# A change to a kernel

A Trainium2 kernel in raw Bass. Each change is traced through the code before it is run; then its result is given, and at the end why.

## The inputs

From the reference program:

~~~python
kernel_name = 'mk_adaln_d1_jaxref_r8_d6f58e'
~~~

The reference program's inputs, by name, type and shape:

~~~text
L0_attn_x: float32 [4, 512, 128]
L0_attn_w_qkv: float32 [384, 128]
L0_attn_b_qkv: float32 [384]
L0_attn_w_out: float32 [128, 128]
L0_attn_b_out: float32 [128]
L0_attn_q_gamma: float32 [16, 8]
L0_attn_k_gamma: float32 [16, 8]
L0_ffn_w_gate: float32 [352, 128]
L0_ffn_w_up: float32 [352, 128]
L0_ffn_w_down: float32 [128, 352]
L0_c: float32 [4, 128]
L0_wmod: float32 [128, 768]
~~~

## The kernel

This version passes the check below. Parts that the changes do not touch are left out, as marked.

~~~python
from contextlib import ExitStack
import numpy as np
import concourse.bass as bass
from concourse import mybir
F32 = mybir.dt.float32
BF16 = mybir.dt.bfloat16
I32 = mybir.dt.int32
ALU = mybir.AluOpType
ACT = mybir.ActivationFunctionType
AX = mybir.AxisListType
P = 128
QB = 16
LN_EPS = 1e-5
# ... lines 14 to 20 left out
LN1_STATS, LN1_RSTD, LN1_APPLY, X_TURN, X_MODULATE = 0, 1, 2, 3, 4
PROJECT = (5, 13)
# ... lines 23 to 33 stand in the diff
W_SCALE, W_ROUND, W_TURN, W_COPY = (25, 27, 29), (26, 28, 30), (8, 10, 12), (9, 11, 13)
def rope_tables(length, heads, dim):
    half = dim // 2
    inv = (1.0 / ROPE_THETA ** (np.arange(half, dtype=np.float32) / half)).astype(np.float32)
# ... lines 38 to 43 left out
def adaln_block(nc, x_in, w_qkv, b_qkv, w_out, b_out, q_gamma, k_gamma, w_gate, w_up, w_down, c_in, w_mod, out):
    B, L, C = x_in.shape
    H, D = q_gamma.shape
    I = w_gate.shape[0]
    T = L // P
    G = H // 4
    U = G * T
    NI = (I + P - 1) // P
# ... lines 52 to 57 stand in the diff
    MAX_ROW = SLOTS * D
    CONSTS = 7
    SCALE = 1.0 / float(np.sqrt(np.float32(D)))
    assert C == P and H * D == P and L == 512 and I % (2 * QB) == 0
    ctx = ExitStack()
    with ctx:
        def sb(name, shape, dt=F32):
            return ctx.enter_context(nc.sbuf_tensor(name, shape, dt))
        def psum(name, shape, dt=F32):
            return ctx.enter_context(nc.psum_tensor(name, shape, dt))
        def sem(name):
            return ctx.enter_context(nc.semaphore(name))
# ... lines 70 to 80 left out
        parts_dram = nc.dram_tensor("parts_scratch", (2, 3, D, H, L), BF16, kind="Internal").ap()
        x_sb = sb("x_sb", [P, B, T, C])
# ... lines 83 to 102 left out
        modb = sb("modb", [P, B, 4, C])
# ... lines 104 to 109 left out
        mv = sb("mv", [P, 2, T, 2])
        lnv = sb("lnv", [P, 2, T])
        rstd = sb("rstd", [P, 2, T])
# ... lines 113 to 121 left out
        q_stack = sb("q_stack", [K_ROWS, 2, H, L], BF16)
        k_stack = sb("k_stack", [K_ROWS, 2, H, L], BF16)
        v_sb = sb("v_sb", [P, 2, T * H, 32])
        probs = sb("probs", [P, 4, 2, L])
        oT = sb("oT", [P, L])
        den = sb("den", [P, T * 4])
        o_tok = sb("o_tok", [P, T, C])
# ... lines 129 to 135 stand in the diff
        h2 = n2[:, :, :].rearrange("p t c -> p (t c)")
        amax = sb("amax", [P, WQ // QB])
# ... lines 138 to 143 left out
        xq = h2
        xqT = sb("xqT", [P, L])
# ... lines 146 to 153 left out
        hq = sb("hq", [P, NI * P])
        hqT = sb("hqT", [P, NI, P])
        ffn_out = sb("ffn_out", [P, C])
        sc = psum("scores", [P, 2, 2, L])
        ps_o = psum("ps_o", [P, L])
        ps_p = psum("ps_p", [P, L])
        ps_t = psum("ps_t", [P, L])
# ... lines 161 to 177 left out
        s_ln2_stats, s_ln2_rstd = sem("ln2_stats_ready"), sem("ln2_rstd_ready")
# ... lines 179 to 182 left out
        s_t_full, s_t_free = sem("tail_bank_full"), sem("tail_bank_free")
# ... lines 184 to 193 left out
        s_pv = sem("pv_done")
        s_ot = sem("o_copied")
        s_xr = sem("residual_base_ready")
        s_x2 = sem("x2_ready")
        s_h2 = sem("h2_ready")
        s_qa = sem("quant_scaled")
        s_qb = sem("quant_rounded")
        s_sig_e, s_sig_c, s_sig = sem("sigmoid_exp_done"), sem("sigmoid_capped"), sem("sigmoid_done")
        s_hid = sem("hidden_ready")
        s_mx_full, s_mx_free = sem("max_scores_full"), sem("max_scores_free")
# ... lines 204 to 210 stand in the diff
        def parts_done(p, s, i=2):
            return 3 * (2 * p + s) + i + 1
# ... lines 213 to 216 left out
        def p_bank(p, i):
            if p == 0 and i in (K_USE, KSS_USE):
                return ps_o
            return ps_f if p == 0 and i == V_USE else ps_p
        def project_at(p, s):
# ... lines 222 to 266 stand in the diff
            return 3 + q_order[key]
        block = ctx.enter_context(nc.Block())
        @block.sync
        def _(sp):
            sp.dma_start(x_sb[:, 0], x_in[0].rearrange("(t p) c -> p t c", p=P)).then_inc(s_x[0], 16)
            sp.dma_start(ident[:, :], ident_dram).then_inc(s_w, 16)
            sp.dma_start(w_rows[:, 0:3, :], w_qkv.rearrange("(i p) c -> p i c", p=C)).then_inc(s_w, 16)
            sp.dma_start(w_rows[:, 3, :], w_out).then_inc(s_w, 16)
            sp.dma_start(cT[:, :], c_in.rearrange("b c -> c b"), allow_slow_non_contiguous=True).then_inc(s_small, 16)
            sp.dma_start(wmod, w_mod).then_inc(s_small, 16)
            sp.dma_start(bias_qk[:, :], b_qkv[0:2 * C].rearrange("(i c) -> c i", c=C),
                         allow_slow_non_contiguous=True).then_inc(s_tables, 16)
            sp.dma_start(cos[:, :], cos_dram).then_inc(s_tables, 16)
# ... lines 280 to 290 left out
            def load_ffn_weights():
# ... lines 292 to 294 left out
                for i, w in ((0, w_gate), (1, w_up)):
                    for n in range(NI):
                        rows = min(P, I - n * P)
                        at = (i * NI + n) * P
                        sp.dma_start(ffn_rows[0:rows, at:at + C], w[n * P:n * P + rows, :]).then_inc(s_fw, 16)
                sp.dma_start(ffn_rows[:, 2 * NI * P:2 * NI * P + I], w_down).then_inc(s_fw, 16)
            def store_parts(p, s):
# ... lines 302 to 312 left out
                src = parts_dram[s].rearrange("a d h n -> a d (h n)")
                for first, count, q_part in ((0, 3, 0), (3, 2, 1), (5, 1, 2)):
                    rows = stack[first * D:(first + count) * D, par].rearrange("r h n -> r (h n)")
                    if s:
                        sp.dma_start(rows, src[0:count].rearrange("a d m -> (a d) m")).then_inc(s_stack[par], 16)
                    else:
                        same = src[q_part].unsqueeze(0).broadcast_to([count, D, H * L])
                        sp.dma_start(rows, same).then_inc(s_stack[par], 16)
            def max_rows(b):
                sp.wait_ge(s_mx_parts, b + 1)
                for i in range(3):
                    row = q_stack[MAX_ROW + i:MAX_ROW + i + 1, b % 2].rearrange("o h (t n) -> o (h t) n", t=T)
# ... lines 325 to 331 stand in the diff
                    unsafe = sp.value_load(flag[0:1, 0:1], min_val=0, max_val=1)
                if 0 <= b < B:
                    with sp.If(unsafe > 0):
                        max_rows(b)
                for tick in range(2 * U):
                    for s in range(2):
                        if b + 1 < B and tick == project_at(b + 1, s) + PARTS:
# ... lines 339 to 350 stand in the diff
                if use:
                    pe.wait_ge(free, use)
# ... lines 353 to 360 left out
            pe.matmul(ps_p[:, B:2 * B], wmod[:, C:2 * C], sil[:, :], start=True, stop=True).then_inc(s_p_full, 1)
# ... lines 362 to 366 left out
            def ffn_weights(i):
                pe.wait_ge(s_qb, i + 1)
                bank(s_f_full, s_f_free, i)
                for n in range(NI):
                    at = (i * NI + n) * P
# ... lines 372 to 394 left out
            def values(p):
                if p:
                    pe.wait_ge(s_rms_read, 2 * p + 2)
                for t in range(T):
                    ins = pe.matmul(p_bank(p, V_USE)[:, t * P:(t + 1) * P], hT[:, t * P:(t + 1) * P], w_T[:, 2, :],
# ... lines 400 to 414 stand in the diff
                if b:
                    pe.wait_ge(s_exp, 2 * U * b)
                for h in range(H):
                    if H * b + h:
                        pe.wait_ge(s_mx_free, H * b + h)
                    for t in range(T):
                        ins = pe.matmul(sc[:, t // 2, t % 2, :], q_stack[0:MAX_ROW, b % 2, h, t * P:(t + 1) * P],
                                        k_stack[0:MAX_ROW, b % 2, h, :], start=True, stop=True)
                    ins.then_inc(s_mx_full, 1)
                pe.wait_ge(s_mx_free, H * (b + 1))
# ... lines 425 to 465 stand in the diff
                psum_bank, _, free, _, need = ffn_bank(f, key, t)
                if need:
# ... lines 468 to 475 stand in the diff
            def hq_turn(f, t):
                pe.wait_ge(s_qb, quant(f, t) + 1)
                out_bank = ffn_use(f, "h", t)
                for n in range(NI):
                    ins = pe.transpose(out_bank[:, n * P:(n + 1) * P], hq[:, n * P:(n + 1) * P], ident[:, :])
                ins.then_inc(s_f_full, 1)
            def down(f, t):
                pe.wait_ge(s_f_free, ffn_bank(f, "h", t)[3] + 1)
                out_bank = ffn_use(f, "d", t)
                for n in range(NI):
                    ins = pe.matmul(out_bank[:, 0:C], hqT[:, n, :], wd_T[:, n, :], start=(n == 0), stop=(n == NI - 1))
                ins.then_inc(s_f_full, 1)
            for b in range(-1, B + 2):
# ... lines 489 to 496 left out
                for tick in range(2 * U):
                    u, second = divmod(tick, 2)
                    if 0 <= b < B:
                        if not second and u + 1 < U:
                            scores(b, u + 1, 0)
# ... lines 502 to 510 stand in the diff
                        for s in range(2):
                            if tick == project_at(b + 1, s):
# ... lines 513 to 516 left out
                            values(b + 1)
                    if b == 0 and tick in MOD_ROWS:
# ... lines 519 to 541 stand in the diff
            def link(ins):
                nonlocal steps
                steps += 1
                ins.then_inc(s_act, 1)
                act.wait_ge(s_act, steps)
            act.preload_act_table_set("natural_log_exp_and_others")
            act.wait_ge(s_small, 32)
            act.activation(sil_e[:, :], cT[:, :], ACT.Exp, scale=-1.0).then_inc(s_sil_e, 1)
# ... lines 550 to 560 stand in the diff
                               scale=1.0 / D).then_inc(s_rms_read, 1)
                act.wait_ge(s_rms_read, 2 * p + s + 1)
                act.activation(rms_inv[:, s, :], rms_inv[:, s, :], ACT.Exp, scale=-0.5).then_inc(s_rms, 1)
            def softmax_exp(b, u, j):
                n = 2 * (U * b + u) + j
                act.wait_ge(s_sc, n + 1)
                if n >= 4:
                    act.wait_ge(s_pv, n // 2 - 1)
                act.activation(probs[:, n % 4], sc[:, j], ACT.Exp).then_inc(s_exp, 1)
            def copy_gate_up(f, t, half):
                psum_bank, full, free, n, _ = ffn_bank(f, f"g{half}", t)
                act.wait_ge(full, n + 1)
                if T * f + t >= 2 and half == 0:
                    act.wait_ge(s_hid, T * f + t - 1)
                act.activation(gu[:, t % 2, :, half * IH:(half + 1) * IH],
                               psum_bank[:, 0:2 * IH].rearrange("p (a n) -> p a n", a=2), ACT.Copy).then_inc(free, 1)
                if half:
                    act.wait_ge(free, n + 1)
                    act.activation(sig[:, t % 2], gu[:, t % 2, 0, :], ACT.Exp, scale=-1.0).then_inc(s_sig_e, 1)
            def sigmoid(f, t):
                act.wait_ge(s_sig_c, T * f + t + 1)
                link(act.activation(sig[:, t % 2], sig[:, t % 2], ACT.Ln, bias=1.0))
                act.activation(sig[:, t % 2], sig[:, t % 2], ACT.Exp, scale=-1.0).then_inc(s_sig, 1)
            for b in range(-1, B + 2):
                for n in range(2) if 0 <= b < B else ():
                    softmax_exp(b, 0, n)
                for tick in range(2 * U):
                    if 0 <= b < B and tick + 2 < 2 * U:
                        softmax_exp(b, tick // 2 + 1, tick % 2)
                    if b + 1 < B:
                        if tick == LN1_RSTD:
                            norm_rstd(0, b + 1)
                        for s in range(2):
                            if tick == project_at(b + 1, s) + RMS:
# ... lines 595 to 609 stand in the diff
            def link(ins):
                nonlocal steps
                steps += 1
                ins.then_inc(s_dve, 1)
                dve.wait_ge(s_dve, steps)
            dve.memset(q_stack[:, 0].rearrange("p h n -> p (h n)").bitcast(F32), 0.0).then_inc(s_q0, 1)
# ... lines 616 to 619 left out
            dve.tensor_tensor(sil[:, :], cT[:, :], sil_e[:, :], ALU.mult).then_inc(s_sil, 1)
# ... lines 621 to 630 left out
            dve.tensor_copy(w_T[:, :, :].rearrange("p i c -> p (i c)"), ps_p[:, :]).then_inc(s_w_T, 1)
            dve.wait_ge(s_p_full, 2)
            dve.tensor_copy(shift_a[:, :], ps_p[:, 0:B])
            dve.tensor_scalar(scale_a[:, :], ps_p[:, B:2 * B], 1.0, None, ALU.add).then_inc(s_mod_a, 1)
            dve.wait_ge(s_mod_a, 1)
            def score_bound():
                dve.wait_ge(s_const, 16 * CONSTS)
                link(dve.tensor_tensor(gam_rows[0:1, 0, :], gam_rows[0:1, 0, :], gam_rows[0:1, 1, :], ALU.mult))
                link(dve.tensor_reduce(bound[0:1, 0:1], gam_rows[0:1, 0, :], AX.X, ALU.max, apply_absolute_value=True))
# ... lines 640 to 650 stand in the diff
                dve.wait_ge(s_ln1_rstd, p + 1)
                for t in range(T):
                    ins = dve.tensor_scalar(xn[:, t, :], x_sb[:, p, t, :], mv[:, 0, t, 0:1], rstd[:, 0, t:t + 1],
                                            ALU.subtract, ALU.mult)
                ins.then_inc(s_xn, 1)
            def x_modulate(p):
                dve.wait_ge(s_p_full, p_use(p, XT_USE) + 1)
                dve.tensor_scalar(hT[:, :], ps_p[:, :], scale_a[:, p:p + 1], shift_a[:, p:p + 1],
                                  ALU.mult, ALU.add).then_inc(s_hT, 1)
# ... lines 660 to 672 left out
            def normalise(p, s):
# ... lines 674 to 676 left out
                if p and 2 * p + s > 2:
                    last = (p, 0) if s else (p - 1, 1)
# ... lines 679 to 684 left out
                ins = dve.tensor_tensor(rest[:, :], normed, parts[:, s, 0, :], ALU.subtract)
# ... lines 686 to 693 left out
            def values(p):
# ... lines 695 to 701 left out
                for t in range(T):
                    ins = dve.tensor_tensor(v_sb[:, p % 2, t * H:(t + 1) * H, 0:D],
# ... lines 704 to 720 left out
            def quant_scale(src, blocks, count):
                slot = count % 2
                if count >= 2:
                    dve.wait_ge(s_qb, count - 1)
                n = blocks * QB
                s3 = src.rearrange("p (b k) -> p b k", k=QB)
                wide = lambda a: a.unsqueeze(2).broadcast_to([P, blocks, QB])
                link(dve.tensor_reduce(amax[:, 0:blocks], s3, AX.X, ALU.max, apply_absolute_value=True))
                dve.tensor_scalar(bscale[:, slot, 0:blocks], amax[:, 0:blocks], 1.0 / 6.0, 1e-12, ALU.mult, ALU.max)
                link(dve.tensor_scalar(bshrunk[:, 0:blocks], amax[:, 0:blocks], TIE_DOWN / 6.0, 1e-12 * TIE_DOWN,
                                       ALU.mult, ALU.max))
                link(dve.reciprocal(brecip[:, 0:blocks], bshrunk[:, 0:blocks]))
                link(dve.tensor_tensor(qn[:, slot, 0:n].rearrange("p (b k) -> p b k", k=QB), s3,
                                       wide(brecip[:, 0:blocks]), ALU.mult))
                link(dve.tensor_scalar(qm[:, slot, 0:n].bitcast(I32), qn[:, slot, 0:n].bitcast(I32), EXP_MASK, None,
                                       ALU.bitwise_and))
                dve.tensor_scalar(qm[:, slot, 0:n], qm[:, slot, 0:n], 1.0, HALF_STEP, ALU.max, ALU.mult).then_inc(s_qa, 1)
# ... lines 738 to 748 left out
            def row_maxima(b):
# ... lines 750 to 756 left out
                dve.tensor_copy(max_turned[:, :], sc[0:H * T, 0, 0, 0:P]).then_inc(s_mx_step, 1)
# ... lines 758 to 762 left out
                dve.wait_ge(s_mx_step, 4 * b + 3)
                dve.tensor_copy(max_parts[:, 1, :], max_rest[:, :]).then_inc(s_mx_step, 1)
# ... lines 765 to 804 stand in the diff
            def hidden(f, t):
                dve.wait_ge(s_sig, T * f + t + 1)
                link(dve.tensor_tensor(hid[:, :], gu[:, t % 2, 0, :], sig[:, t % 2], ALU.mult))
                dve.tensor_tensor(hid[:, :], gu[:, t % 2, 1, :], hid[:, :], ALU.mult).then_inc(s_hid, 1)
                dve.wait_ge(s_hid, T * f + t + 1)
                quant_scale(hid[:, :], NH, quant(f, t))
            def copy_hq(f, t):
                psum_bank, full, free, n, _ = ffn_bank(f, "h", t)
                dve.wait_ge(full, n + 1)
                dve.tensor_copy(hqT[:, :, :].rearrange("p n c -> p (n c)"), psum_bank[:, 0:NI * P]).then_inc(free, 1)
            def gate_out(f, t):
                psum_bank, full, free, n, _ = ffn_bank(f, "d", t)
                dve.wait_ge(full, n + 1)
                if T * f + t:
                    dve.wait_ge(s_y, T * f + t)
                dve.tensor_tensor(ffn_out[:, :], psum_bank[:, 0:C], modb[:, f, 3, :], ALU.mult).then_inc(free, 1)
            for b in range(-1, B + 2):
# ... lines 822 to 824 left out
                if 0 <= b < B:
# ... lines 826 to 851 stand in the diff
                            x_modulate(p)
# ... lines 853 to 863 left out
                    if b == 0 and tick in W_SCALE:
# ... lines 865 to 891 stand in the diff
            def link(ins):
                nonlocal steps
                steps += 1
                ins.then_inc(s_pool, 1)
                pool.wait_ge(s_pool, steps)
# ... lines 897 to 902 left out
            pool.memset(flat(k_stack[32:64, 0]), TWO_ONES).then_inc(s_clear, 1)
# ... lines 904 to 916 left out
            def square(p, s):
# ... lines 918 to 920 left out
                pool.tensor_tensor(rot_sq[:, s, :], rot[:, s, :], rot[:, s, :], ALU.mult).then_inc(s_sq, 1)
# ... lines 922 to 926 left out
            def residual_base(p):
                if p == 0:
                    pool.wait_ge(s_mod, 1)
# ... lines 930 to 940 stand in the diff
                    pool.wait_ge(s_qb, count)
                pool.wait_ge(s_qa, count + 1)
                link(pool.tensor_tensor(qr[:, 0:n], qn[:, slot, 0:n], qm[:, slot, 0:n], ALU.add))
                link(pool.tensor_tensor(qr[:, 0:n], qr[:, 0:n], qm[:, slot, 0:n], ALU.subtract))
                pool.tensor_tensor(dst.rearrange("p (b k) -> p b k", k=QB), qr[:, 0:n].rearrange("p (b k) -> p b k", k=QB),
                                   bscale[:, slot, 0:blocks].unsqueeze(2).broadcast_to([P, blocks, QB]),
                                   ALU.mult).then_inc(s_qb, 1)
# ... lines 948 to 969 stand in the diff
                                square(b + 1, s)
# ... lines 971 to 999 left out
~~~

## The check

Each version is built for the chip and then run in the instruction-level simulator with its race detector on. The run must end, and the outputs must be finite and agree with the reference within bounds. A version can fail by a data race, a semaphore race, a deadlock, NaN or inf, wrong values, a read of memory that it has not written, or a refusal by the build. The simulator fills memory that was never written with NaN and refuses most reads of bytes that still belong to an earlier tile. The race detector takes semaphore waits and drains, with what follows from them, as order. Queue order serves between TensorE's matmuls and transposes, except in the row-tile case below; on another engine it does not order a compute instruction's write after an earlier compute instruction's read, whatever the distance. It also counts as data races, when nothing orders them, two engines on one PSUM bank and 32-partition quadrant, reads included; two matmuls from different row tiles of one tiling mode into one bank and quadrant; and two Pool instructions in which different Q7 cores both read or both write the same 16 partitions, the cores being counted from each operand's start partition. A wait on an engine's compute instruction covers its earlier compute instructions. Most reads of SBUF or PSUM bytes last written under another tensor's name are refused, padding included.

## Change 1, to the kernel above

~~~diff
--- before.py
+++ after.py
@@ -23,11 +23,12 @@
 FIRST_PROJECT = (5, 6)
 TERMS, SQUARE, SUM_SQUARES, RMS, NORMALISE, SPLIT, PARTS = 1, 2, 5, 6, 7, 9, 10
 VALUES, FIRST_VALUES, BOUND = 21, 7, 9
-TAIL_COPY, TAIL_TURN, TAIL_DIVIDE = 0, 1, 2
-CHANNELS_TURN, CHANNELS_COPY, PROJECT_OUT, GATE_A, RESIDUAL = 3, 4, 5, 6, 7
-LN2_STATS, LN2_RSTD, LN2_APPLY = 8, 9, 10
-XQ_SCALE, XQ_ROUND, XQ_TURN, XQ_COPY = 13, 15, 19, 20
-TILE_FIRST, TILE_PITCH, LATE_PITCH = 21, 8, 4
+COPY, TURN, DIVIDE, C_TURN, C_COPY, PROJECT_OUT, GATE_A, RESIDUAL = range(8)
+LN2_STATS, LN2_RSTD, LN2_APPLY, XQ_SCALE, XQ_ROUND, XQ_TURN, XQ_COPY, FIRST, PITCH = range(8, 17)
+WHOLE = (0, 1, 2, 3, 4, 5, 6, 7, 8, 9, 10, 13, 15, 20, 20, 22, 8)
+BEFORE_LAST = (0, 1, 2, 3, 4, 5, 6, 7, 8, 9, 10, 13, 15, 19, 20, 21, 4)
+HALF_1 = (0, 1, 2, 3, 4, 5, 6, 7, 8, 9, 10, 11, 12, 15, 16, 17, 4)
+HALF_2 = (0, 1, 2, 3, 4, 5, 6, 7, 8, 9, 10, 11, 12, 15, 16, 17, 4)
 GATE_UP, GU_COPY, CAP, SIGMOID, HIDDEN, ROUND = (0, 2), (1, 3), 4, 5, 6, 8
 H_TURN, H_COPY, DOWN, GATE_B, ADD, STORE = 12, 13, 14, 15, 16, 17
 MOD_ROWS, CLEAR_SECOND, MOD_FINISH, BASE_0 = (1, 3, 5, 7), 8, 11, 16
@@ -52,6 +53,7 @@
     IH = I // 2
     IL = I - (NI - 1) * P
     NX, NH = C // QB, I // QB
+    X2S = 3
     SLOTS = 6
     K_ROWS = 96
     STACK_LOADS = 2 * 3
@@ -129,7 +131,7 @@
         xr = sb("xr", [P, 2, T, C])
         attn_out = sb("attn_out", [P, T, C])
         o_cT = attn_out[:, :, :].rearrange("p t c -> p (t c)")
-        x2 = sb("x2", [P, 2, T, C])
+        x2 = sb("x2", [P, X2S, T, C])
         mod_t1, mod_t2 = x2[:, 0], x2[:, 1]
         WQ = T * C
         n2 = sb("n2", [P, T, C])
@@ -204,7 +206,7 @@
         s_mx_step = sem("max_split_step")
         s_mx_turned, s_mx_parts, s_mx_stored = sem("max_turned"), sem("max_parts_ready"), sem("max_rows_stored")
         s_y = sem("y_ready")
-        s_out = [sem(f"output_stored_{i}") for i in range(2)]
+        s_out = [sem(f"output_stored_{i}") for i in range(X2S)]
         P0, T0, F0 = 2, B, 3
         XT_USE, Q_USE, QSS_USE, K_USE, KSS_USE, V_USE = range(6)
         FIRST_ORDER = (XT_USE, Q_USE, K_USE, V_USE, QSS_USE, KSS_USE)
@@ -222,45 +224,53 @@
             return (PROJECT if p else FIRST_PROJECT)[s]
         def values_at(p):
             return VALUES if p else FIRST_VALUES
-        def tile_at(f, t):
-            return TILE_FIRST + (TILE_PITCH if f < B - 2 else LATE_PITCH) * t
-        def following(b, tick):
-            return [(f, 2 * U * (b - 1 - f) + tick) for f in (b - 2, b - 1) if 0 <= f < B]
+        jobs = [(b, 0, T) for b in range(B - 1)] + [(B - 1, 0, T // 2), (B - 1, T // 2, T // 2)]
+        J = len(jobs)
+        stages = [WHOLE] * (B - 2) + [BEFORE_LAST, HALF_1, HALF_2]
+        def units_done(j, g):
+            b, t0, nt = jobs[j]
+            return U * b + G * t0 + nt * (g + 1)
+        def groups_due(b, tick, stage):
+            return [(j, g) for j in range(J) for g in range(G)
+                    if 2 * U * b + tick - 2 * units_done(j, g) == stages[j][stage]]
+        def jobs_due(b, tick, stage):
+            return [j for j in range(J) if 2 * U * b + tick - 2 * units_done(j, G - 1) == stages[j][stage]]
+        def tiles_due(b, tick, after):
+            return [(f, t0 + i) for j, (f, t0, nt) in enumerate(jobs) for i in range(nt)
+                    if 2 * U * b + tick - 2 * units_done(j, G - 1) == stages[j][FIRST] + stages[j][PITCH] * i + after]
         t_order, f_order, g_order, q_order = {}, {}, {}, {}
         for b in range(B + 2):
             for tick in range(2 * U):
-                for g in range(G - 1):
-                    if b < B and tick == 2 * T * (g + 1) + TAIL_TURN:
-                        t_order[b, "g", g] = len(t_order)
-                for f, r in following(b, tick):
-                    for key, at in (((f, "g", G - 1), TAIL_TURN), ((f, "c"), CHANNELS_TURN), ((f, "p"), PROJECT_OUT),
-                                    ((f, "x"), XQ_TURN)):
-                        if r == at:
-                            t_order[key] = len(t_order)
-                    if r == XQ_SCALE:
-                        q_order[f, "x"] = len(q_order)
-                    for t in range(T):
-                        for key, at in (("g0", GATE_UP[0]), ("g1", GATE_UP[1]), ("h", H_TURN), ("d", DOWN)):
-                            if r == tile_at(f, t) + at:
-                                order = g_order if key[0] == "g" and f >= B - 2 else f_order
-                                order[f, key, t] = len(order)
-                        if r == tile_at(f, t) + HIDDEN:
-                            q_order[f, t] = len(q_order)
+                for j, g in groups_due(b, tick, TURN):
+                    t_order[j, "g", g] = len(t_order)
+                for key, stage in (("c", C_TURN), ("p", PROJECT_OUT), ("x", XQ_TURN)):
+                    for j in jobs_due(b, tick, stage):
+                        t_order[j, key] = len(t_order)
+                for j in jobs_due(b, tick, XQ_SCALE):
+                    q_order[j, "x"] = len(q_order)
+                for key, after in (("g0", GATE_UP[0]), ("g1", GATE_UP[1]), ("h", H_TURN), ("d", DOWN)):
+                    for f, t in tiles_due(b, tick, after):
+                        order = g_order if key[0] == "g" and f >= B - 2 else f_order
+                        order[f, key, t] = len(order)
+                for f, t in tiles_due(b, tick, HIDDEN):
+                    q_order[f, t] = len(q_order)
         def ffn_bank(f, key, t):
             gate = key[0] == "g" and f >= B - 2
             order, base = (g_order, 0) if gate else (f_order, F0)
             full, free = (s_g_full, s_g_free) if gate else (s_f_full, s_f_free)
             late = (sc[:, 0, 0], sc[:, 0, 1], sc[:, 1, 0], sc[:, 1, 1]) if gate else (ps_f[:, :], ps_o[:, :], ps_t[:, :])
-            def bank_of(f, k):
-                if f == B - 1:
+            def bank_of(f, t, k):
+                if f == B - 1 and t >= T // 2:
                     return k % len(late)
                 return len(late) if gate else 0
             n = order[f, key, t]
-            mine = bank_of(f, n)
-            before = [i for (g, _, _), i in order.items() if i < n and bank_of(g, i) == mine]
+            mine = bank_of(f, t, n)
+            before = [i for (g, _, u), i in order.items() if i < n and bank_of(g, u, i) == mine]
             need = base + 1 + max(before) if before else base
-            bank = ps_p[:, :] if gate and f < B - 1 else late[mine]
+            bank = ps_p[:, :] if mine == 4 else late[mine]
             return bank, full, free, base + n, need
+        def job_of(f, t):
+            return max(j for j in range(J) if jobs[j][0] == f and jobs[j][1] <= t)
         def t_use(*key):
             return T0 + t_order[key]
         def quant(*key):
@@ -325,7 +335,7 @@
                     sp.dma_start(row, max_parts[:, i, :]).then_inc(s_mx_stored, 16)
             def store_out(f, t):
                 sp.wait_ge(s_y, T * f + t + 1)
-                sp.dma_start(out[f, t * P:(t + 1) * P, :], x2[:, f % 2, t, :]).then_inc(s_out[f % 2], 16)
+                sp.dma_start(out[f, t * P:(t + 1) * P, :], x2[:, f % X2S, t, :]).then_inc(s_out[f % X2S], 16)
             for b in range(-1, B + 2):
                 if b == 0:
                     sp.wait_ge(s_flag, 1)
@@ -339,12 +349,10 @@
                             store_parts(b + 1, s)
                     if b == 0 and tick == CLEAR_SECOND + 1:
                         load_ffn_weights()
-                    for f, r in following(b, tick):
-                        for t in range(T):
-                            if r == tile_at(f, t) + STORE:
-                                store_out(f, t)
-            for i in range(2):
-                sp.wait_ge(s_out[i], 16 * T * ((B - i + 1) // 2))
+                    for f, t in tiles_due(b, tick, STORE):
+                        store_out(f, t)
+            for i in range(X2S):
+                sp.wait_ge(s_out[i], 16 * T * ((B - i + X2S - 1) // X2S))
         @block.tensor
         def _(pe):
             def bank(full, free, use):
@@ -400,15 +408,24 @@
                                     start=True, stop=True)
                 ins.then_inc(s_p_full, 1)
             def scores(b, u, j):
-                g, kt, n = u // T, u % T, 2 * (U * b + u) + j
+                n = 2 * (U * b + u) + j
                 if u == 0 and j == 0:
                     pe.wait_ge(s_stack[b % 2], 16 * STACK_LOADS * (b // 2 + 1))
                 if n >= 2:
                     pe.wait_ge(s_exp, n - 1)
-                for i in range(2):
-                    h = 4 * g + 2 * j + i
-                    ins = pe.matmul(sc[:, j, i, :], k_stack[:, b % 2, h, kt * P:(kt + 1) * P],
-                                    q_stack[:, b % 2, h, :], start=True, stop=True)
+                if b < B - 1:
+                    g, kt = u // T, u % T
+                    for i in range(2):
+                        h = 4 * g + 2 * j + i
+                        ins = pe.matmul(sc[:, j, i, :], k_stack[:, b % 2, h, kt * P:(kt + 1) * P],
+                                        q_stack[:, b % 2, h, :], start=True, stop=True)
+                else:
+                    half, g, kt = 2 * u // U, u * 2 // T % G, 2 * u % T + j
+                    for i in range(4):
+                        h, at = 4 * g + i, i % 2 * (L // 2)
+                        ins = pe.matmul(sc[:, j, i // 2, at:at + L // 2], k_stack[:, b % 2, h, kt * P:(kt + 1) * P],
+                                        q_stack[:, b % 2, h, half * (L // 2):(half + 1) * (L // 2)],
+                                        start=True, stop=True)
                 ins.then_inc(s_sc, 1)
             def row_maxima(b):
                 pe.wait_ge(s_stack[b % 2], 16 * STACK_LOADS * (b // 2 + 1))
@@ -425,41 +442,58 @@
                 pe.transpose(sc[0:H * T, 0, 0, 0:P], neg_max[:, :], ident[:, :]).then_inc(s_mx_turned, 1)
                 pe.wait_ge(s_mx_stored, 16 * 3 * (b + 1))
             def weigh_values(b, u):
-                g, kt, n = u // T, u % T, U * b + u
+                n = U * b + u
                 pe.wait_ge(s_exp, 2 * n + 2)
                 if u == 0:
                     pe.wait_ge(s_v, b + 1)
-                if kt == 0 and G * b + g:
-                    pe.wait_ge(s_ot, G * b + g)
-                for i in range(4):
-                    ins = pe.matmul(ps_o[32 * i:32 * i + 32, :], v_sb[:, b % 2, kt * H + 4 * g + i, :],
-                                    probs[:, (2 * n + i // 2) % 4, i % 2, :], start=(kt == 0), stop=(kt == T - 1))
+                if b < B - 1:
+                    g, kt = u // T, u % T
+                    if kt == 0 and G * b + g:
+                        pe.wait_ge(s_ot, G * b + g)
+                    for i in range(4):
+                        ins = pe.matmul(ps_o[32 * i:32 * i + 32, :], v_sb[:, b % 2, kt * H + 4 * g + i, :],
+                                        probs[:, (2 * n + i // 2) % 4, i % 2, :], start=(kt == 0), stop=(kt == T - 1))
+                else:
+                    half, g = 2 * u // U, u * 2 // T % G
+                    if 2 * u % T == 0:
+                        pe.wait_ge(s_ot, G * (b + half) + g)
+                    for j in range(2):
+                        kt = 2 * u % T + j
+                        for i in range(4):
+                            at = i % 2 * (L // 2)
+                            ins = pe.matmul(ps_o[32 * i:32 * i + 32, 0:L // 2],
+                                            v_sb[:, b % 2, kt * H + 4 * g + i, :],
+                                            probs[:, (2 * n + j) % 4, i // 2, at:at + L // 2],
+                                            start=(kt == 0), stop=(kt == T - 1))
                 ins.then_inc(s_pv, 1)
-            def group_turn(b, g):
-                if b == 0 and g == 0:
+            def group_turn(j, g):
+                if j == 0 and g == 0:
                     pe.wait_ge(s_const, 16 * CONSTS)
-                pe.wait_ge(s_ot, G * b + g + 1)
-                bank(s_t_full, s_t_free, t_use(b, "g", g))
+                pe.wait_ge(s_ot, G * j + g + 1)
+                bank(s_t_full, s_t_free, t_use(j, "g", g))
                 width = 4 * (D + 1)
-                for t in range(T):
+                for t in range(jobs[j][2]):
                     ins = pe.matmul(ps_t[:, t * width:(t + 1) * width], oT[:, t * P:(t + 1) * P], sel[:, :],
                                     start=True, stop=True)
                 ins.then_inc(s_t_full, 1)
-            def channels_turn(b):
-                bank(s_t_full, s_t_free, t_use(b, "c"))
-                for t in range(T):
+            def channels_turn(j):
+                _, t0, nt = jobs[j]
+                bank(s_t_full, s_t_free, t_use(j, "c"))
+                for t in range(t0, t0 + nt):
                     ins = pe.transpose(ps_t[:, t * P:(t + 1) * P], o_tok[:, t, :], ident[:, :])
                 ins.then_inc(s_t_full, 1)
-            def project_out(b):
-                bank(s_t_full, s_t_free, t_use(b, "p"))
-                for t in range(T):
+            def project_out(j):
+                _, t0, nt = jobs[j]
+                bank(s_t_full, s_t_free, t_use(j, "p"))
+                for t in range(t0, t0 + nt):
                     ins = pe.matmul(ps_t[:, t * P:(t + 1) * P], o_cT[:, t * P:(t + 1) * P], w_T[:, 3, :],
                                     start=True, stop=True)
                 ins.then_inc(s_t_full, 1)
-            def xq_turn(f):
-                pe.wait_ge(s_qb, quant(f, "x") + 1)
-                bank(s_t_full, s_t_free, t_use(f, "x"))
-                for t in range(T):
+            def xq_turn(j):
+                _, t0, nt = jobs[j]
+                pe.wait_ge(s_qb, quant(j, "x") + 1)
+                bank(s_t_full, s_t_free, t_use(j, "x"))
+                for t in range(t0, t0 + nt):
                     ins = pe.transpose(ps_t[:, t * P:(t + 1) * P], xq[:, t * C:(t + 1) * C], ident[:, :])
                 ins.then_inc(s_t_full, 1)
             def ffn_use(f, key, t):
@@ -468,8 +502,8 @@
                     pe.wait_ge(free, need)
                 return psum_bank
             def gate_up(f, t, half):
-                if t == 0 and half == 0:
-                    pe.wait_ge(s_t_free, t_use(f, "x") + 1)
+                if half == 0:
+                    pe.wait_ge(s_t_free, t_use(job_of(f, t), "x") + 1)
                 out_bank = ffn_use(f, f"g{half}", t)
                 pe.matmul(out_bank[:, 0:2 * IH], xqT[:, t * P:(t + 1) * P], wgu[:, half].rearrange("p a n -> p (a n)"),
                           start=True, stop=True).then_inc(ffn_bank(f, f"g{half}", t)[1], 1)
@@ -502,9 +536,8 @@
                             scores(b, u + 1, 1)
                         if second:
                             weigh_values(b, u)
-                        for g in range(G - 1):
-                            if tick == 2 * T * (g + 1) + TAIL_TURN:
-                                group_turn(b, g)
+                    for j, g in groups_due(b, tick, TURN):
+                        group_turn(j, g)
                     if b + 1 < B:
                         if tick == X_TURN:
                             x_turn(b + 1)
@@ -519,23 +552,16 @@
                         mod_rows(MOD_ROWS.index(tick))
                     if b == 1 and tick in W_TURN:
                         ffn_weights(W_TURN.index(tick))
-                    for f, r in following(b, tick):
-                        if r == TAIL_TURN:
-                            group_turn(f, G - 1)
-                        if r == CHANNELS_TURN:
-                            channels_turn(f)
-                        if r == PROJECT_OUT:
-                            project_out(f)
-                        if r == XQ_TURN:
-                            xq_turn(f)
-                        for t in range(T):
-                            for half in range(2):
-                                if r == tile_at(f, t) + GATE_UP[half]:
-                                    gate_up(f, t, half)
-                            if r == tile_at(f, t) + H_TURN:
-                                hq_turn(f, t)
-                            if r == tile_at(f, t) + DOWN:
-                                down(f, t)
+                    for stage, step in ((C_TURN, channels_turn), (PROJECT_OUT, project_out), (XQ_TURN, xq_turn)):
+                        for j in jobs_due(b, tick, stage):
+                            step(j)
+                    for half in range(2):
+                        for f, t in tiles_due(b, tick, GATE_UP[half]):
+                            gate_up(f, t, half)
+                    for f, t in tiles_due(b, tick, H_TURN):
+                        hq_turn(f, t)
+                    for f, t in tiles_due(b, tick, DOWN):
+                        down(f, t)
         @block.scalar
         def _(act):
             steps = 0
@@ -550,11 +576,11 @@
             def mod_copy(b):
                 act.wait_ge(s_t_full, b + 1)
                 act.activation(modb[:, b].rearrange("p a c -> p (a c)"), ps_t[:, :], ACT.Copy).then_inc(s_t_free, 1)
-            def norm_rstd(which, n):
+            def norm_rstd(which, n, t0=0, nt=T):
                 stats, ready = ((s_ln1_stats, s_ln1_rstd), (s_ln2_stats, s_ln2_rstd))[which]
                 act.wait_ge(stats, n + 1)
-                link(act.activation(lnv[:, which], mv[:, which, :, 1], ACT.Ln, bias=LN_EPS))
-                act.activation(rstd[:, which], lnv[:, which], ACT.Exp, scale=-0.5).then_inc(ready, 1)
+                link(act.activation(lnv[:, which, t0:t0 + nt], mv[:, which, t0:t0 + nt, 1], ACT.Ln, bias=LN_EPS))
+                act.activation(rstd[:, which, t0:t0 + nt], lnv[:, which, t0:t0 + nt], ACT.Exp, scale=-0.5).then_inc(ready, 1)
             def rms(p, s):
                 act.wait_ge(s_p_full, p_use(p, (QSS_USE, KSS_USE)[s]) + 1)
                 act.activation(rms_inv[:, s, :], p_bank(p, (QSS_USE, KSS_USE)[s])[:, :], ACT.Ln, bias=RMS_EPS,
@@ -595,15 +621,13 @@
                                 rms(b + 1, s)
                     if b == 0 and tick - 1 in MOD_ROWS:
                         mod_copy(MOD_ROWS.index(tick - 1))
-                    for f, r in following(b, tick):
-                        if r == LN2_RSTD:
-                            norm_rstd(1, f)
-                        for t in range(T):
-                            for half in range(2):
-                                if r == tile_at(f, t) + GU_COPY[half]:
-                                    copy_gate_up(f, t, half)
-                            if r == tile_at(f, t) + SIGMOID:
-                                sigmoid(f, t)
+                    for j in jobs_due(b, tick, LN2_RSTD):
+                        norm_rstd(1, j, *jobs[j][1:])
+                    for half in range(2):
+                        for f, t in tiles_due(b, tick, GU_COPY[half]):
+                            copy_gate_up(f, t, half)
+                    for f, t in tiles_due(b, tick, SIGMOID):
+                        sigmoid(f, t)
         @block.vector
         def _(dve):
             steps = 0
@@ -640,11 +664,11 @@
                 dve.tensor_scalar(flag[:, :], bound[0:1, 0:1], SAFE_SCORE / (D * SCALE), None,
                                   ALU.is_gt).then_inc(s_flag, 1)
                 link(dve.tensor_scalar(gam[:, 0:1], gam[:, 0:1], SCALE, None, ALU.mult))
-            def layer_stats(which, n, src):
-                for t in range(T):
+            def layer_stats(which, src, t0=0, nt=T):
+                for t in range(t0, t0 + nt):
                     ins = dve.bn_stats(st[:, which, t, :], src[:, t, :])
                 link(ins)
-                for t in range(T):
+                for t in range(t0, t0 + nt):
                     ins = dve.bn_aggr(mv[:, which, t, :], st[:, which, t, :])
                 ins.then_inc((s_ln1_stats, s_ln2_stats)[which], 1)
             def ln1_apply(p):
@@ -765,40 +789,60 @@
                 dve.wait_ge(s_mx_step, 4 * b + 4)
                 dve.tensor_tensor(max_parts[:, 2, :], max_rest[:, :], max_parts[:, 1, :],
                                   ALU.subtract).then_inc(s_mx_parts, 1)
-            def copy_o(b, g):
-                dve.wait_ge(s_pv, U * b + T * (g + 1))
-                if G * b + g:
-                    last = t_use(b, "g", g - 1) if g else t_use(b - 1, "g", G - 1)
+            def copy_o(j, g):
+                n = jobs[j][2] * P
+                dve.wait_ge(s_pv, units_done(j, g))
+                if G * j + g:
+                    last = t_use(j, "g", g - 1) if g else t_use(j - 1, "g", G - 1)
                     dve.wait_ge(s_t_full, last + 1)
-                dve.tensor_copy(oT[:, :], ps_o[:, :]).then_inc(s_ot, 1)
-            def divide(b, g):
-                dve.wait_ge(s_t_full, t_use(b, "g", g) + 1)
-                o = ps_t[:, 0:T * 4 * (D + 1)].rearrange("p (t j r) -> p t j r", t=T, j=4)
-                link(dve.reciprocal(den[:, :].rearrange("p (t j o) -> p t j o", t=T, o=1), o[:, :, :, D:D + 1]))
-                dst = o_tok[:, :, 4 * D * g:4 * D * (g + 1)].rearrange("p t (j d) -> p t j d", d=D)
-                wide = den[:, :].rearrange("p (t j o) -> p t j o", t=T, o=1).broadcast_to([P, T, 4, D])
-                dve.tensor_tensor(dst, o[:, :, :, 0:D], wide, ALU.mult).then_inc(s_t_free, 1)
-            def channels_copy(b):
-                dve.wait_ge(s_t_full, t_use(b, "c") + 1)
-                if b:
-                    dve.wait_ge(s_x2, b)
-                dve.tensor_copy(o_cT, ps_t[:, :]).then_inc(s_t_free, 1)
-            def gate_a(b):
-                dve.wait_ge(s_t_full, t_use(b, "p") + 1)
-                dve.tensor_tensor(attn_out[:, :, :], ps_t[:, :].rearrange("p (t c) -> p t c", t=T),
-                                  modb[:, b, 0, :].unsqueeze(1).broadcast_to([P, T, C]), ALU.mult).then_inc(s_t_free, 1)
-            def ln2_apply(f):
-                dve.wait_ge(s_ln2_rstd, f + 1)
-                if f:
-                    dve.wait_ge(s_t_full, t_use(f - 1, "x") + 1)
-                for t in range(T):
-                    ins = dve.scalar_tensor_tensor(n2[:, t, :], x2[:, f % 2, t, :], mv[:, 1, t, 0:1], modb[:, f, 2, :],
+                dve.tensor_copy(oT[:, 0:n], ps_o[:, 0:n]).then_inc(s_ot, 1)
+            def divide(j, g):
+                _, t0, nt = jobs[j]
+                dve.wait_ge(s_t_full, t_use(j, "g", g) + 1)
+                o = ps_t[:, 0:nt * 4 * (D + 1)].rearrange("p (t j r) -> p t j r", t=nt, j=4)
+                inverse = den[:, 0:nt * 4].rearrange("p (t j o) -> p t j o", t=nt, o=1)
+                link(dve.reciprocal(inverse, o[:, :, :, D:D + 1]))
+                dst = o_tok[:, t0:t0 + nt, 4 * D * g:4 * D * (g + 1)].rearrange("p t (j d) -> p t j d", d=D)
+                dve.tensor_tensor(dst, o[:, :, :, 0:D], inverse.broadcast_to([P, nt, 4, D]), ALU.mult).then_inc(s_t_free, 1)
+            def channels_copy(j):
+                _, t0, nt = jobs[j]
+                dve.wait_ge(s_t_full, t_use(j, "c") + 1)
+                if j:
+                    dve.wait_ge(s_x2, j)
+                at = slice(t0 * P, (t0 + nt) * P)
+                dve.tensor_copy(o_cT[:, at], ps_t[:, at]).then_inc(s_t_free, 1)
+            def gate_a(j):
+                b, t0, nt = jobs[j]
+                dve.wait_ge(s_t_full, t_use(j, "p") + 1)
+                at = slice(t0, t0 + nt)
+                dve.tensor_tensor(attn_out[:, at, :], ps_t[:, :].rearrange("p (t c) -> p t c", t=T)[:, at, :],
+                                  modb[:, b, 0, :].unsqueeze(1).broadcast_to([P, nt, C]), ALU.mult).then_inc(s_t_free, 1)
+            def ln2_stats(j):
+                b, t0, nt = jobs[j]
+                dve.wait_ge(s_x2, j + 1)
+                layer_stats(1, x2[:, b % X2S], t0, nt)
+            def ln2_apply(j):
+                b, t0, nt = jobs[j]
+                dve.wait_ge(s_ln2_rstd, j + 1)
+                if j:
+                    dve.wait_ge(s_t_full, t_use(j - 1, "x") + 1)
+                for t in range(t0, t0 + nt):
+                    ins = dve.scalar_tensor_tensor(n2[:, t, :], x2[:, b % X2S, t, :], mv[:, 1, t, 0:1], modb[:, b, 2, :],
                                                    ALU.subtract, ALU.mult)
                 link(ins)
-                for t in range(T):
-                    ins = dve.scalar_tensor_tensor(n2[:, t, :], n2[:, t, :], rstd[:, 1, t:t + 1], modb[:, f, 1, :],
+                for t in range(t0, t0 + nt):
+                    ins = dve.scalar_tensor_tensor(n2[:, t, :], n2[:, t, :], rstd[:, 1, t:t + 1], modb[:, b, 1, :],
                                                    ALU.mult, ALU.add)
                 ins.then_inc(s_h2, 1)
+            def xq_scale(j):
+                _, t0, nt = jobs[j]
+                dve.wait_ge(s_h2, j + 1)
+                quant_scale(h2[:, t0 * C:(t0 + nt) * C], nt * NX, quant(j, "x"))
+            def xq_copy(j):
+                _, t0, nt = jobs[j]
+                dve.wait_ge(s_t_full, t_use(j, "x") + 1)
+                at = slice(t0 * P, (t0 + nt) * P)
+                dve.tensor_copy(xqT[:, at], ps_t[:, at]).then_inc(s_t_free, 1)
             def cap(f, t):
                 dve.wait_ge(s_sig_e, T * f + t + 1)
                 dve.tensor_scalar(sig[:, t % 2], sig[:, t % 2], SIG_CAP, None, ALU.min).then_inc(s_sig_c, 1)
@@ -826,26 +870,20 @@
                     with dve.If(unsafe > 0):
                         row_maxima(b)
                 for tick in range(2 * U):
-                    if 0 <= b < B:
-                        for g in range(G - 1):
-                            if tick == 2 * T * (g + 1) + TAIL_COPY:
-                                copy_o(b, g)
-                            if tick == 2 * T * (g + 1) + TAIL_DIVIDE:
-                                divide(b, g)
-                    for f, r in following(b, tick):
-                        if r == TAIL_COPY:
-                            copy_o(f, G - 1)
-                        if r == TAIL_DIVIDE:
-                            divide(f, G - 1)
-                        if r == CHANNELS_COPY:
-                            channels_copy(f)
-                        if r == GATE_A:
-                            gate_a(f)
+                    for stage, step in ((COPY, copy_o), (DIVIDE, divide)):
+                        for j, g in groups_due(b, tick, stage):
+                            step(j, g)
+                    for stage, step in ((C_COPY, channels_copy), (GATE_A, gate_a), (XQ_COPY, xq_copy)):
+                        for j in jobs_due(b, tick, stage):
+                            step(j)
+                    for after, step in ((H_COPY, copy_hq), (GATE_B, gate_out), (CAP, cap)):
+                        for f, t in tiles_due(b, tick, after):
+                            step(f, t)
                     if b + 1 < B:
                         p = b + 1
                         if tick == LN1_STATS and p:
                             dve.wait_ge(s_x[p], 16)
-                            layer_stats(0, p, x_sb[:, p])
+                            layer_stats(0, x_sb[:, p])
                         if tick == LN1_APPLY:
                             ln1_apply(p)
                         if tick == X_MODULATE:
@@ -865,27 +903,11 @@
                         ffn_weight_scale(W_SCALE.index(tick))
                     if b == 1 and tick in W_COPY:
                         ffn_weight_copy(W_COPY.index(tick))
-                    for f, r in following(b, tick):
-                        if r == LN2_STATS:
-                            dve.wait_ge(s_x2, f + 1)
-                            layer_stats(1, f, x2[:, f % 2])
-                        if r == LN2_APPLY:
-                            ln2_apply(f)
-                        if r == XQ_SCALE:
-                            dve.wait_ge(s_h2, f + 1)
-                            quant_scale(h2, T * NX, quant(f, "x"))
-                        if r == XQ_COPY:
-                            dve.wait_ge(s_t_full, t_use(f, "x") + 1)
-                            dve.tensor_copy(xqT[:, :], ps_t[:, :]).then_inc(s_t_free, 1)
-                        for t in range(T):
-                            if r == tile_at(f, t) + CAP:
-                                cap(f, t)
-                            if r == tile_at(f, t) + HIDDEN:
-                                hidden(f, t)
-                            if r == tile_at(f, t) + H_COPY:
-                                copy_hq(f, t)
-                            if r == tile_at(f, t) + GATE_B:
-                                gate_out(f, t)
+                    for stage, step in ((LN2_STATS, ln2_stats), (LN2_APPLY, ln2_apply), (XQ_SCALE, xq_scale)):
+                        for j in jobs_due(b, tick, stage):
+                            step(j)
+                    for f, t in tiles_due(b, tick, HIDDEN):
+                        hidden(f, t)
         @block.gpsimd
         def _(pool):
             steps = 0
@@ -930,11 +952,14 @@
                 pool.wait_ge(s_x[p], 16)
                 link(pool.tensor_tensor(xr[:, p % 2], x_sb[:, p], gate_bo[:, p, :].unsqueeze(1).broadcast_to([P, T, C]),
                                         ALU.add))
-            def residual(b):
-                if b >= 2:
-                    pool.wait_ge(s_out[b % 2], 16 * T * (b // 2))
-                pool.wait_ge(s_t_free, t_use(b, "p") + 1)
-                pool.tensor_tensor(x2[:, b % 2], attn_out[:, :, :], xr[:, b % 2], ALU.add).then_inc(s_x2, 1)
+            def residual(j):
+                b, t0, nt = jobs[j]
+                if b >= X2S:
+                    pool.wait_ge(s_out[b % X2S], 16 * T * (b // X2S))
+                pool.wait_ge(s_t_free, t_use(j, "p") + 1)
+                at = slice(t0, t0 + nt)
+                pool.tensor_tensor(x2[:, b % X2S, at, :], attn_out[:, at, :], xr[:, b % 2, at, :],
+                                   ALU.add).then_inc(s_x2, 1)
             def quant_round(dst, blocks, count):
                 n, slot = blocks * QB, count % 2
                 if count:
@@ -948,22 +973,21 @@
             def add_residual(f, t):
                 _, _, free, n, _ = ffn_bank(f, "d", t)
                 pool.wait_ge(free, n + 1)
-                pool.tensor_tensor(x2[:, f % 2, t, :], ffn_out[:, :], x2[:, f % 2, t, :], ALU.add).then_inc(s_y, 1)
+                pool.tensor_tensor(x2[:, f % X2S, t, :], ffn_out[:, :], x2[:, f % X2S, t, :], ALU.add).then_inc(s_y, 1)
             for b in range(-1, B + 2):
                 for tick in range(2 * U):
-                    for f, r in following(b, tick):
-                        if r == RESIDUAL:
-                            residual(f)
-                        if r == XQ_ROUND:
-                            quant_round(xq, T * NX, quant(f, "x"))
-                        for t in range(T):
-                            if r == tile_at(f, t) + ROUND:
-                                if T * f + t:
-                                    last = ffn_bank(f, "h", t - 1) if t else ffn_bank(f - 1, "h", T - 1)
-                                    pool.wait_ge(last[1], last[3] + 1)
-                                quant_round(hq[:, 0:I], NH, quant(f, t))
-                            if r == tile_at(f, t) + ADD:
-                                add_residual(f, t)
+                    for j in jobs_due(b, tick, RESIDUAL):
+                        residual(j)
+                    for j in jobs_due(b, tick, XQ_ROUND):
+                        _, t0, nt = jobs[j]
+                        quant_round(xq[:, t0 * C:(t0 + nt) * C], nt * NX, quant(j, "x"))
+                    for f, t in tiles_due(b, tick, ROUND):
+                        if T * f + t:
+                            last = ffn_bank(f, "h", t - 1) if t else ffn_bank(f - 1, "h", T - 1)
+                            pool.wait_ge(last[1], last[3] + 1)
+                        quant_round(hq[:, 0:I], NH, quant(f, t))
+                    for f, t in tiles_due(b, tick, ADD):
+                        add_residual(f, t)
                     if b + 1 < B:
                         for s in range(2):
                             if tick == project_at(b + 1, s) + SQUARE:
~~~

### Trace

1. The hunks in order.
 - Constants: stage numbers become index names into four 17-entry tuples (`WHOLE`, `BEFORE_LAST`, `HALF_1`, `HALF_2`).
 - `X2S = 3`: `x2` gains a third slot and `s_out` a third semaphore.
 - Scheduling: `following` and `tile_at` become `jobs`, `groups_due`, `jobs_due`, `tiles_due`. `t_order`, `g_order`, `f_order`, `q_order` and `ffn_bank` are rebuilt.
 - Sync: `store_out` and the final waits use `X2S`.
 - PE: the last batch splits its queries into halves in `scores` and `weigh_values` (banks `sc`, `ps_o`). The `ps_t` steps go by job, and `gate_up` waits per job.
 - ACT: `norm_rstd` takes tile ranges; the tick loop is reordered.
 - DVE: `copy_o` through `xq_copy` go by job; the loop is reordered.
 - Pool: `residual`, `quant_round` and `add_residual` go by job and `X2S`.

2. Sizes. `C == P` and `L == 512` give T=4. `MAX_ROW = SLOTS * D` plus three rows must fit K_ROWS=96, and `k_stack[32:64, 0]` set to `TWO_ONES` fits a MAX_ROW of 48, so D=8. Then H=16, G=4, U=16, and a batch has 32 ticks; `VALUES = 21` is then a reachable tick. `MOD_ROWS` has four entries, each filling one `modb[:, b]`, so B=4.
 Jobs are (0,0,4), (1,0,4), (2,0,4), (3,0,2), (3,2,2). `stages` has 2+3=5 entries and every tuple has 17.

3. Job ends in global ticks 32b+tick: `2 * units_done(j, 3)` gives 32, 64, 96 for jobs 0 to 2. Job 3: 2·(48+0+8)=112. Job 4: 2·(48+8+8)=128.
 Tile starts: job 1, 64+22=86, 94, 102, 110. Job 2, 96+21=117, 121, 125, 129. Job 3, 112+17=129, 133. Job 4, 145, 149. Tiles (2,3) and (3,0) both start at 129. This needs a check on everything double-buffered by tile.

4. Do split scores and values match? In batch 3, u=0..7 is half 0, with `g = u*2//4%4` = 0,0,1,1,2,2,3,3 and `kt = 2*u%4 + j` = 0,1,2,3 over two units. Head i of `sc[:, j, i // 2, at:...]` is read back as `probs[:, (2 * n + j) % 4, i // 2, at:...]`. The two matmuls sharing a bank each start and stop alone on disjoint columns, so clearing written-bits costs nothing. `ps_o` sees kt=0 as start in each 32-partition quadrant. At u=8 the wait is `s_ot >= 4*(3+1)+0` = 16, the number of copies through job 3. These agree.

5. Is the `ps_t` order the same on PE and in `t_order`? At tick 115 both channels_turn(3) and xq_turn(2) are due. `t_order` gives "c" then "x"; PE runs C_TURN then XQ_TURN; DVE at 116 runs channels_copy then xq_copy. At 117 the group turn of job 4 precedes project_out(3), and at 118 DVE runs divide, then gate_a. The order holds.

6. Can `x2` or `xqT` be overwritten early? residual(3) waits `s_out[0] >= 16*4*1` = 64, the four stores of batch 0, which it needs. xq_copy(3) at 128 writes columns 0:256 after `s_t_full` from the PE transpose at 127. PE's gate_up of (2,0) and (2,1) at 117 to 123 comes earlier. The Trainium skill's TensorE page states that matmuls complete in program order, so that wait covers those reads. gate_up(2,3) reads columns 384:512, which are not written.

7. Banks. For f=2 and for f=3 with t<2, `bank_of` returns 4, hence `ps_p`, serial through `need`. For f=3, t≥2, `ps_t` is entered after the wait on xq_copy(4) in `gate_up`. `ps_o` is entered after group_turn(4,3) has waited for `s_ot`. `sc` is entered after the last `s_exp` wait. No two users are unordered.

8. Quantiser order near the overlap: job 3's scale and hidden(2,0) both fall at 123, "x" first in `q_order` and on DVE. Pool rounds x at 124 and (2,0) at 125. Job 4's scale and hidden(3,1) at 139 are rounded at 140 and 141. Consistent.

9. Now the `gu` slots at the overlap. `copy_gate_up` has `if T * f + t >= 2 and half == 0: act.wait_ge(s_hid, T * f + t - 1)`. For (3,0) this is `s_hid >= 11`. Each `hidden` adds one in tile order, so the eleventh is hidden(2,2), tile index 10.
 When does ACT do that copy? `GU_COPY[0]` = 1, so at 129+1=130. Can hidden(2,2) have run? It is due on DVE at 125+6=131 and opens with `dve.wait_ge(s_sig, T * f + t + 1)`, which is `s_sig >= 11`. The eleventh `s_sig` comes from sigmoid(2,2) on ACT, due at 125+5=130, the same tick.

10. Order inside ACT's tick 130: the loop first runs `for half in range(2): for f, t in tiles_due(b, tick, GU_COPY[half]): copy_gate_up(f, t, half)`, and only then `for f, t in tiles_due(b, tick, SIGMOID): sigmoid(f, t)`. So ACT issues copy(2,3,0), whose wait is `s_hid >= 10` and is met by hidden(2,1) at 127. It then waits at copy(3,0,0) for `s_hid >= 11`. sigmoid(2,2) stands behind that wait in ACT's own stream.
 Could another increment fill the count? `s_hid` is incremented only in `hidden`, once per tile, and DVE reaches hidden(2,2) before (2,3). hidden(2,2) waits for the eleventh `s_sig`, and `s_sig` comes only from `sigmoid`. The cycle is ACT copy(3,0,0) → DVE hidden(2,2) → ACT sigmoid(2,2), behind the copy.

11. Why an ordinary pitch of 4 escapes: tile t copies at 4t+1, and the tile two earlier runs its sigmoid at 4(t-2)+5 = 4t-3, four ticks before. Here (2,2) starts at 125 and (3,0) at 129, only 4 apart instead of 8, so the copy at +5 meets the sigmoid at +5 and the copy is issued first. B only shifts every tick by the same amount, so B=4 is not essential.

12. Remaining places. The `x2` growth is 2048 bytes per partition, and the total cannot be formed. Partial `norm_rstd`, `divide` and `xq_copy` use matching `t0:t0+nt` ranges. The final waits give `s_out` 128, 64, 64 for slots 0, 1, 2, which matches batches {0,3}, {1}, {2}.

13. Weighing: no race or unwritten read was found ahead of tick 130. The cycle of step 10 depends on instruction order and semaphore counts alone, so it closes on every schedule. The forecast is a hang, with ACT stopped at the first gate copy of the last batch's tile 0.

Verdict before the run: it deadlocks (chance of passing: 4 in 100).

### Result

The version deadlocked.

~~~text
DeadlockException: Deadlock detected!
simulate(): machine quiescent with 22 timeline(s) still parked — deadlock:
  core 0 I-1900: parked on SemWait { wait: SyncWait { sync_type: semaphore, id: 136, ant_name: Some("gate_bank_free"), wait_mode: sem_ge_imm, wait_value: Some(8), wait_reg: None }, receive_overhead_ns: 29 }
  core 0 I-233: parked on SemWait { wait: SyncWait { sync_type: semaphore, id: 164, ant_name: Some("y_ready"), wait_mode: sem_ge_imm, wait_value: Some(9), wait_reg: None }, receive_overhead_ns: 0 }
  core 0 I-2573: parked on SemWait { wait: SyncWait { sync_type: semaphore, id: 157, ant_name: Some("hidden_ready"), wait_mode: sem_ge_imm, wait_value: Some(11), wait_reg: None }, receive_overhead_ns: 8 }
[cut]
~~~

## Trying a fix

Steps 9 and 10 found this. The parked wait "hidden_ready" 11 is `copy_gate_up` of tile (3,0). "gate_bank_free" 8 is PE at `gate_up(2,3,1)`, whose `need` counts that copy. "y_ready" 9 is likely SP's `store_out(2,0)`. The list is cut. `HALF_1`'s FIRST must clear tick 129.

~~~diff
--- before.py
+++ after.py
@@ -28,5 +28,5 @@
 WHOLE = (0, 1, 2, 3, 4, 5, 6, 7, 8, 9, 10, 13, 15, 20, 20, 22, 8)
 BEFORE_LAST = (0, 1, 2, 3, 4, 5, 6, 7, 8, 9, 10, 13, 15, 19, 20, 21, 4)
-HALF_1 = (0, 1, 2, 3, 4, 5, 6, 7, 8, 9, 10, 11, 12, 15, 16, 17, 4)
+HALF_1 = (0, 1, 2, 3, 4, 5, 6, 7, 8, 9, 10, 11, 12, 15, 16, 21, 4)
 HALF_2 = (0, 1, 2, 3, 4, 5, 6, 7, 8, 9, 10, 11, 12, 15, 16, 17, 4)
 GATE_UP, GU_COPY, CAP, SIGMOID, HIDDEN, ROUND = (0, 2), (1, 3), 4, 5, 6, 8
~~~

Tile starts become 117, 121, 125, 129, 133, 137, 145, 149, so each copy follows the sigmoid two tiles earlier. The single `hqT` is also safe: each turn again follows the previous `down`, which reordering ACT alone would not give. `hidden(3,0)` now meets job 4's scale at 139, with "x" first in `q_order`, on DVE and on Pool. Job 4's `xqT` copy writes other columns. A fault after tick 130 that the hang hid remains the risk. Chance of passing: 85 in 100.

The patched version passed the check.

The pass confirms that the cycle is gone; the patched version was not run on a chip. The patch cures the fault: it moves tiles (3,0) and (3,1) four ticks later in the program's own schedule and adds no wait. It gives up the shared start of (2,3) and (3,0) and keeps the split of the last batch. `HALF_2` can stay, since its first tile starts at 145, eight ticks after (3,1).

## Why change 1 failed

The rule is the code's own wait and issue order: an engine cannot pass a wait whose increment needs a later instruction of its own stream. Before the change, the last two batches had a pitch of 4 and started 32 ticks apart, so each of their gate copies came at least four ticks after the sigmoid two tiles earlier. A chip would hang too: the Trainium skill's page on debugging hangs names unsatisfiable semaphore waits as a cause.

The trace in hindsight. The forecast was right, and steps 9 and 10 decided it.

Two steps need correction. Step 7's `bank_of` result of 4 holds only for the gate keys; for "h" and "d" of the same tiles it is 0, which is `ps_f`. Step 7 also did not follow `need` across the interleaved tiles: the wait of (2,3,"g1") is a consequence of the same cycle.

Step 8 compared only issue order and was wrong to stop at "Consistent". By the code there is a second cycle, which no run showed. `hidden(3,1)` on DVE at 139 waits in `quant_scale` for Pool's rounding of (3,0), which waits for `hq_turn(2,3)` on PE. That turn needs `ps_f` freed by `gate_out(2,2)`, which DVE issues only at 140. In the patched version `hidden(3,1)` moves to 143, so this cycle is gone too.

The single `hqT` held a fault of another kind, which no run showed: `hq_turn(2,3)` and `hq_turn(3,0)` both fell at 141, ahead of `down(2,3)` at 143. The `need` of that `down` counts the copy of (3,0), so it would have read `hqT` after the second copy had overwritten it. The start at 133 separates them.

Step 2 inferred D=8 and B=4; the parked values 11 and 9 fit T=4 and B=4, while D=8 is not shown by them.

To carry over. When a schedule table moves work so that two tile sequences meet, recompute the distance between neighbours across the seam. Check that every instruction of the waiting engine on which the awaited increment depends, directly or through other engines, is issued before that wait, including the order within one tick. Do the same for every single buffer and every bank that both sequences use.
